# A change to a kernel

A Trainium2 kernel in raw Bass. Each change is traced through the code before it is run; then its result is given, and at the end why.

## The inputs

The reference program's inputs, by name, type and shape:

~~~text
L0_attn_x: float32 [1, 2048, 256]
L0_attn_w_qkv: float32 [768, 256]
L0_attn_w_out: float32 [256, 256]
L0_ffn_rg_w: float32 [16, 256]
L0_ffn_ru_w: float32 [16, 256]
L0_ffn_extra_scale: float32 [16]
L0_ffn_extra_bias: float32 [16]
L0_ffn_Wg: float32 [16, 176, 256]
L0_ffn_Wu: float32 [16, 176, 256]
L0_ffn_Wd: float32 [16, 256, 176]
L0_ffn_Sg: float32 [352, 256]
L0_ffn_Su: float32 [352, 256]
L0_ffn_Sd: float32 [256, 352]
L0_c: float32 [1, 256]
L0_wmod: float32 [256, 1536]
~~~

## The kernel

This version passes the check below. Parts that the changes do not touch are left out, as marked.

~~~python
from contextlib import ExitStack
import concourse.bass as bass
from concourse import mybir
P = 128
S_LEN, D = 2048, 256
HEADS, DH = 16, 16
CH = 64
KD = D // P
TILES = S_LEN // P
GROUPS = TILES // 2
NE, TOPK, FI = 16, 4, 176
FH = FI // 2
SH_I = 2 * FI
SH_K = -(-SH_I // P)
EPS = 1e-5
SCALE = 1.0 / DH ** 0.5
BIG = 2.0 ** 100
HALF = 2 * DH
VALID = 3 * HALF
MASKS = 2 * (CH - 1)
WIN = 3 * CH
CAP = S_LEN + P
STEPS = (S_LEN * TOPK + NE * (P - 1)) // P
ONE_V = 2 * DH
VC = ONE_V + 1
WIDE = 3
# ... lines 27 to 37 left out
PLACES = TOPK * S_LEN
# ... lines 39 to 46 left out
def plain(eng):
    eng.nop(nofuse=True)
# ... lines 49 to 59 left out
def runs(n, low, high=None):
    return not isinstance(n, int) or (n >= low and (high is None or n <= high))
class Chain:
    def __init__(self, eng, sem, base):
        self.eng, self.sem, self.base, self.k = eng, sem, base, 0
    def mark(self, ins):
        ins.then_inc(self.sem, 1)
        self.k += 1
        return self
    def wait(self, is_plain=False):
        self.eng.wait_ge(self.sem, self.base + self.k)
        if is_plain:
            plain(self.eng)
def three(eng, out, pairs):
    for i, (l_hi, l_lo, r_hi, r_lo) in enumerate(pairs):
        for j, (a, b) in enumerate(((l_hi, r_hi), (l_lo, r_hi), (l_hi, r_lo))):
            mm = eng.matmul(out, a, b, start=(i + j == 0), stop=(i == len(pairs) - 1 and j == 2))
    return mm
# ... lines 78 to 82 left out
        ch.mark(eng.scalar_tensor_tensor(out=a, in0=y, scalar=-0.5, in1=y, op0=ALU.mult, op1=ALU.mult)).wait()
        ch.mark(eng.tensor_tensor(b, a, v, ALU.mult)).wait()
        to = rs[:, :] if i == 2 else y
        ch.mark(eng.scalar_tensor_tensor(out=to, in0=b, scalar=1.5, in1=y, op0=ALU.add, op1=ALU.mult)).wait()
    ch.mark(eng.scalar_tensor_tensor(out=nm[:, :], in0=mv[:, :, 0], scalar=-1.0, in1=rs[:, :], op0=ALU.mult, op1=ALU.mult))
def load_queries(eng, T, g, loaded):
    for r in range(3):
        rows = T["q_scr"][g, r % 2].rearrange("m c (d h) x -> (c d) m (h x)", d=DH)
        eng.dma_start(T["QC"][r * HALF:(r + 1) * HALF].rearrange("p (m h) j x -> p m (h j x)", m=2).bitcast(F32), rows).then_inc(loaded, 16)
def load_keys(eng, T, g, par, m, loaded):
    hs = slice(m * HEADS // 2, (m + 1) * HEADS // 2)
    for r in range(3):
        rows = T["k_scr"][g, r // 2, m].rearrange("c (d h) x -> (c d) (h x)", d=DH)
        eng.dma_start(T["K2"][par][r * HALF:(r + 1) * HALF, hs, :].rearrange("p h x -> p (h x)").bitcast(F32), rows).then_inc(loaded, 16)
def send_rows(eng, T, t, par):
    for k in range(TOPK):
        eng.indirect_dma_start(T["xs_scr"], bass.IndirectOffsetOnAxis(ap=T["slot_u"][:, par, t % 2, k:k + 1], axis=0),
                               T["h2"][:, t, :], None).then_inc(T["disp"][t], 16)
def fill_up(nc, eng, A, T, low, high):
    for e in range(low, high):
        row = eng.value_load(T["pad_i"][0:1, e:e + 1])
        row = nc.s_assert_within(row, 0, NE * CAP, skip_runtime_bounds_check_because="a count of at most 2048 rows")
        eng.dma_start(T["xs_scr"][bass.ds(row, P), :], A["pads"][e * P:(e + 1) * P, :]).then_inc(T["pad_st"], 16)
def load_raw(eng, A, T, low, high, loaded):
    at = slice(low, high)
    eng.dma_start(T["raw"][:, at, 0:W_GU], A["egu"][:, at].rearrange("p e k x -> p e (k x)")).then_inc(loaded, 16)
    eng.dma_start(T["raw"][0:FH, at, W_GU:W_EXP], A["ed"][:, at].rearrange("p e k x -> p e (k x)")).then_inc(loaded, 16)
def project_qkv(nc, A, T, ctx, own):
    def sb(name, shape, dt=F32):
        return ctx.enter_context(nc.sbuf_tensor(name, shape, dt))
    def pb(name, shape):
        return ctx.enter_context(nc.psum_tensor(name, shape, F32))
    def sem(name):
        return own.enter_context(nc.semaphore(name))
    def sems(name, n):
        return [sem(f"{name}{i}") for i in range(n)]
    ident, iota_e, mod, VW, K2, MM = [T[x] for x in ("ident", "iota_e", "mod", "VW", "K2", "MM")]
# ... lines 120 to 129 left out
    c_tmp = sb("c_tmp", [P, 4, KD])
    c_col = sb("c_col", [P, KD, P])
    wmod = lent(KD, 6 * D)
    ones_f = sb("ones_f", [P, P])
    gate_a = sb("gate_a", [P, D])
    g_tmp = sb("g_tmp", [P, 3, D])
    w_raw = lent(KD, 4 * D)
    w_hl = sb("w_hl", [P, KD, 2, 3 * D], F32R)
    r_raw = sb("r_raw", [P, KD, 2 * NE])
    mk_raw = sb("mk_raw", [MASKS + 1, 2, P])
    tri_raw = sb("tri_raw", [P, 2, P])
    x_in = lent(2, 2, D)
    ln_st = sb("ln_st", [P, 2, 6])
    ln_mv = sb("ln_mv", [P, 2, 2])
    ln_nw = sb("ln_nw", [P, 4, 2])
    ln_rs = sb("ln_rs", [P, 2])
    ln_nm = sb("ln_nm", [P, 2])
    xn = lent(2, D)
# ... lines 148 to 155 stand in the diff
    c_ld, wm_ld, w_ld, k_ld, e_ld = sem("c_ld"), sems("wm_ld", 2), sem("w_ld"), sem("k_ld"), sem("e_ld")
# ... lines 157 to 168 stand in the diff
        body(0, 0, 0)
        with eng.Fori(0, GROUPS // 2 - 2) as i:
            body(2 * i + 1, 1, i)
            body(2 * i + 2, 0, i + 1)
        for g in range(GROUPS - 3, GROUPS):
            body(g, g % 2, g // 2)
    @block.sync
    def _(eng):
        eng.dma_start(c_in[:, :], A["c"]).then_inc(c_ld, 16)
        def load_in(tiles, par):
            for j, n in enumerate(tiles):
                for c in range(2):
                    src = x_t[n, c] if not isinstance(n, int) or n >= 0 else (A["x"][0:CH, :], x_t[TILES - 1, 0])[c]
                    eng.dma_start(x_in[c * CH:(c + 1) * CH, par, j, :], src).then_inc(xin_ld[par], 16)
        load_in((-1, -1), 1)
        eng.dma_start(wmod[:, :, 0:2 * D], A["wmod"][:, :, 0:2 * D]).then_inc(wm_ld[0], 16)
        load_in((0, 1), 0)
        eng.dma_start(ident[:, :], A["ident"]).then_inc(k_ld, 16)
        eng.dma_start(tri_raw[:, :, :], A["tris"]).then_inc(k_ld, 16)
        eng.dma_start(mk_raw[:, :, :], A["masks"]).then_inc(k_ld, 16)
        eng.dma_start(iota_e[:, :, :], A["iotas"]).then_inc(k_ld, 16)
        eng.dma_start(T["half"][:, :], A["halves"]).then_inc(k_ld, 16)
        eng.dma_start(T["ids"][:, :], A["ids"]).then_inc(z_st, 16)
        eng.dma_start(T["steps_c"][:, :], A["steps"]).then_inc(z_st, 16)
        eng.wait_ge(ln1_act, 2)
        load_in((2, 3), 1)
        eng.wait_ge(ln1_act, 4)
        load_in((4, 5), 0)
        def group(g, u, i):
            if runs(g, 0, GROUPS - 4):
                eng.wait_ge(ln1_act, 2 * g + 6)
                plain(eng)
                load_in((2 * g + 6, 2 * g + 7), 1 - u)
# ... lines 202 to 218 stand in the diff
    def _(eng):
        for j, w in enumerate(("wq", "wk", "wv", "wo")):
            eng.dma_start(w_raw[:, :, j * D:(j + 1) * D], A[w]).then_inc(w_ld, 16)
        eng.dma_start(wmod[:, :, 2 * D:6 * D], A["wmod"][:, :, 2 * D:6 * D]).then_inc(wm_ld[1], 16)
        eng.dma_start(r_raw[:, :, 0:NE], A["rg"]).then_inc(e_ld, 16)
        eng.dma_start(r_raw[:, :, NE:2 * NE], A["ru"]).then_inc(e_ld, 16)
        eng.dma_start(esc[:, 0, :], A["escale"].partition_broadcast(P)).then_inc(e_ld, 16)
        eng.dma_start(esc[:, 1, :], A["ebias"].partition_broadcast(P)).then_inc(e_ld, 16)
        eng.wait_ge(c_ld, 16)
        eng.activation(c_tmp[:, 0, :], c_in[:, :], ACT.Exp, scale=-1.0).then_inc(c_exp, 1)
        def normalise_x(g, par):
            eng.wait_ge(ln1_dve, L1_OPS * (g + 2))
            if runs(g, 0):
                eng.wait_ge(ln1_mod, g + 1)
            for j in range(2):
                eng.activation(xn[:, j, :], x_in[:, par, j, :], ACT.Identity, bias=ln_nm[:, j:j + 1],
                               scale=ln_rs[:, j:j + 1]).then_inc(ln1_act, 1)
        def h_hi(g, par, tiles):
            eng.wait_ge(th1_mm, g + 2)
# ... lines 238 to 244 stand in the diff
        normalise_x(-1, 1)
        normalise_x(0, 0)
        eng.wait_ge(w_ld, 64)
        eng.activation(w_hl[:, :, 0, :], w_raw[:, :, 0:3 * D], ACT.Copy).then_inc(w_hi, 1)
        h_hi(-1, 1, (1,))
# ... lines 250 to 269 stand in the diff
        for_groups(eng, group)
    @block.gpsimd
    def _(eng):
        for i in range(2):
            eng.memset(K2[i][VALID:VALID + 1, :, :].bitcast(F32), 0.0).then_inc(valid_set, 1)
        eng.wait_ge(valid_set, 2)
        eng.memset(K2[0][VALID:VALID + 1, :, 0:CH].bitcast(F32), -BIG).then_inc(valid_set, 1)
        eng.memset(T["QC"][VALID:VALID + 1, :, :, :].bitcast(F32), 1.0).then_inc(valid_set, 1)
        eng.wait_ge(valid_set, 4)
        def modulate(g):
            eng.wait_ge(ln1_act, 2 * g + 4)
            if runs(g, 0):
                eng.wait_ge(h1_ready, g + 1)
            eng.tensor_tensor(h_t[:, :, :], xn[:, :, :], mod[:, 1:2, :].broadcast_to([P, 2, D]), ALU.mult).then_inc(ln1_mod, 1)
            eng.wait_ge(ln1_mod, g + 2)
            if runs(g, 0):
                eng.wait_ge(th1_mm, g + 1)
            eng.tensor_tensor(h[:, :, :], h_t[:, :, :], mod[:, 0:1, :].broadcast_to([P, 2, D]), ALU.add).then_inc(h1_ready, 1)
# ... lines 288 to 294 stand in the diff
            last = b[:, :, 2 * CH:3 * CH]
            eng.tensor_scalar(a[:, :, 0:CH], last.bitcast(F32), 1.0, None, ALU.mult).then_inc(carry, 1)
        eng.wait_ge(mod_cp, 2)
        modulate(-1)
# ... lines 299 to 315 stand in the diff
        ch.mark(eng.reciprocal(c_tmp[:, 2, :], c_tmp[:, 1, :])).wait()
        ch.mark(eng.tensor_tensor(c_tmp[:, 3, :], c_in[:, :], c_tmp[:, 2, :], ALU.mult)).wait()
        for k in range(KD):
            eng.tensor_scalar(c_col[:, k, :], ones_f[:, :], c_tmp[:, 3, k:k + 1], None, ALU.mult).then_inc(c_col_done, 1)
        def stats(g, par, count):
            ch = Chain(eng, ln1_dve, L1_OPS * (g + 1))
            eng.wait_ge(xin_ld[par], 64 * count)
            if runs(g, 0):
                eng.wait_ge(ln1_act, 2 * g + 2)
                ch.wait()
            plain(eng)
            for j in range(2):
                ch.mark(eng.bn_stats(ln_st[:, j, :], x_in[:, par, j, :]))
            ch.wait(True)
            for j in range(2):
                ch.mark(eng.bn_aggr(ln_mv[:, j, :], ln_st[:, j, :]))
            ch.wait()
            inverse_std(eng, ch, ln_mv, ln_nw, ln_rs, ln_nm)
            assert ch.k == L1_OPS
        def h_lo(g, par, tiles):
            v = TH[par][:, :].rearrange("p (j k c q) -> p j k c q", j=2, k=KD, c=2)
            eng.wait_ge(hT_hi, 2 * g + 3)
            for j in tiles:
                eng.tensor_tensor(hT[:, par, :, 1, :, CH * (1 + j):CH * (2 + j)], v[:, j],
                                  f(hT[:, par, :, 0, :, CH * (1 + j):CH * (2 + j)]), ALU.subtract).then_inc(hT_lo, 1)
        stats(-1, 1, 1)
        stats(0, 0, 1)
        eng.wait_ge(mod_mm, 1)
        eng.tensor_scalar(mod[:, 0, :], QB[0][:, 0:D], 1.0, None, ALU.mult).then_inc(mod_cp, 1)
        eng.tensor_scalar(mod[:, 1, :], QB[0][:, D:2 * D], 1.0, None, ALU.add).then_inc(mod_cp, 1)
        eng.wait_ge(w_hi, 1)
        eng.tensor_tensor(w_hl[:, :, 1, :], w_raw[:, :, 0:3 * D], f(w_hl[:, :, 0, :]), ALU.subtract).then_inc(w_lo, 1)
        stats(1, 1, 2)
        h_lo(-1, 1, (1,))
        h_lo(0, 0, (0, 1))
        eng.wait_ge(mod_mm, 3)
        eng.tensor_scalar(mod[:, 2, :], VB[0][:, D:2 * D], 1.0, None, ALU.mult).then_inc(mod_cp, 1)
        eng.tensor_scalar(mod[:, 3, :], VB[1][:, 0:D], 1.0, None, ALU.add).then_inc(mod_cp, 1)
        for i, raw in enumerate((VB[0][:, 0:D], VB[1][:, D:2 * D])):
            ch = Chain(eng, gate_dve, 5 * i)
            if i:
                ch.wait()
            ch.mark(eng.tensor_scalar(g_tmp[:, 2, :], raw, -1.0, 0.25, ALU.mult, ALU.max))
            ch.mark(eng.tensor_scalar(g_tmp[:, 1, :], raw, 0.0, 2.0, ALU.is_ge, ALU.mult)).wait()
# ... lines 360 to 384 stand in the diff
                h_lo(g + 1, 1 - u, (0, 1))
# ... lines 386 to 392 stand in the diff
        stats(2, 0, 2)
        for_groups(eng, group)
    @block.tensor
    def _(eng):
        def modulation(b, bank):
            for k in range(KD):
                mm = eng.matmul(bank[:, :], c_col[:, k, :], wmod[:, k, 2 * D * b:2 * D * (b + 1)], start=(k == 0),
                                stop=(k == KD - 1))
            mm.then_inc(mod_mm, 1)
        def transpose_h(g, par, tiles):
            eng.wait_ge(h1_ready, g + 2)
            if runs(g, 1):
                eng.wait_ge(hT_lo, 2 * g - 1)
            for j in tiles:
                for k in range(KD):
# ... lines 408 to 413 stand in the diff
        eng.wait_ge(wm_ld[1], 16)
        modulation(1, VB[0])
        modulation(2, VB[1])
        eng.wait_ge(k_ld, 80)
        transpose_h(-1, 1, (1,))
        transpose_h(0, 0, (0, 1))
        eng.wait_ge(w_lo, 1)
        eng.wait_ge(mod_cp, 2)
        def group(g, u, i):
            eng.wait_ge(hT_lo, 2 * g + 3)
            eng.wait_ge(carry, g + 1)
            for j in range(4):
                if runs(g, 1):
                    eng.wait_ge(qk_lo, 4 * g + j - 3)
                cols = slice((j // 2) * D + (j % 2) * P, (j // 2) * D + (j % 2) * P + P)
                if j < 2:
                    dst = QB[j][:, 0:2 * P].rearrange("p (c x) -> p c x", c=2)
                    src = [[hT[:, u, k, hl, :, CH:WIN] for hl in range(2)] for k in range(KD)]
                else:
                    dst = QB[j][:, 0:2 * WIN]
                    src = [[hT[:, u, k, hl, :, :] for hl in range(2)] for k in range(KD)]
# ... lines 435 to 452 stand in the diff
        return ctx.enter_context(nc.sbuf_tensor(name, shape, dt))
    def pb(name, shape):
        return ctx.enter_context(nc.psum_tensor(name, shape, F32))
    def sem(name):
        return own.enter_context(nc.semaphore(name))
    def sems(name, n):
        return [sem(f"{name}{i}") for i in range(n)]
    ident, iota_e, mod, VW, QC, K2, MM = [T[x] for x in ("ident", "iota_e", "mod", "VW", "QC", "K2", "MM")]
    mask_key, mask_qry, tri, r_hl, esc, wo_hl = [T[x] for x in ("mask_key", "mask_qry", "tri", "r_hl", "esc", "wo_hl")]
    half = T["half"]
    Q2 = [sb(f"Q2_{i}", [VALID + 1, HEADS, 2, CH], F32R) for i in range(4)]
    x_res = sb("x_res", [P, 4, D])
    x1 = T["x1"]
    ln_st = sb("ln2_st", [P, 2, 6])
    ln_mv = sb("ln2_mv", [P, 2, 2])
    ln_nw = sb("ln2_nw", [P, 4, 2])
    ln_rs = sb("ln2_rs", [P, 2])
    ln_nm = sb("ln2_nm", [P, 2])
    neg_m = sb("neg_m", [P, 2, HEADS])
    mT = sb("mT", [HEADS, 2, P], F32R)
# ... lines 473 to 497 left out
    X, Y = pb("X", [P, 512]), pb("Y", [P, 512])
    SB = [pb(f"SB{i}", [P, 512]) for i in range(2)]
    TB = [pb(f"TB{i}", [P, 512]) for i in range(2)]
    O = pb("O", [P, 2, 512])
    first, xres_ld = sem("first"), sems("xres_ld", 4)
    q_ld, keys_ld, q_spread, kv_zero = sem("q_ld"), sems("keys_ld", 2), sem("q_spread"), sem("kv_zero")
    s_mm, s_red, mt_mm, mt_cp = sem("s_mm"), sem("s_red"), sem("mt_mm"), sem("mt_cp")
    mm_ld = sems("mm_ld", 2)
    st_mm, exp_done, pv_mm, nrm = sem("st_mm"), sem("exp_done"), sem("pv_mm"), sem("nrm")
    to_mm, oT_hi, oT_lo, out_mm, res_done = sem("to_mm"), sem("oT_hi"), sem("oT_lo"), sem("out_mm"), sem("res_done")
    ln2_dve, ln2_act, ln2_mod, h2_ready = [sem(x) for x in ("ln2_dve", "ln2_act", "ln2_mod", "h2_ready")]
    th2_mm, h2T_hi, h2T_lo = sem("th2_mm"), sem("h2T_hi"), sem("h2T_lo")
    x1_st, h2_st = sems("x1_st", 4), sems("h2_st", 2)
    r_mm, r_act, r_dve, r_pool, rank_mm, p_dve = [sem(x) for x in ("r_mm", "r_act", "r_dve", "r_pool", "rank_mm", "p_dve")]
    cnt_mm, cnt_cp, tb, col_mm, step_tab = [sem(x) for x in ("cnt_mm", "cnt_cp", "tb", "col_mm", "step_tab")]
# ... lines 513 to 516 left out
    def _(eng):
# ... lines 518 to 521 left out
        def load_res(n, t):
            if runs(n, 4):
                eng.wait_ge(res_done, n - 3)
                plain(eng)
            for c in range(2):
                eng.dma_start(x_res[c * CH:(c + 1) * CH, t, :], x_t[n, c]).then_inc(xres_ld[t], 16)
        def put_max(n, p2):
            eng.wait_ge(mt_cp, n + 1)
            plain(eng)
            if runs(n, 2):
                eng.wait_ge(st_mm, 4 * n - 4)
            eng.dma_start(MM[p2][MASKS:MASKS + 1, :].bitcast(F32).rearrange("o (h x) -> o h x", h=HEADS),
                          mT[:, p2, :].bitcast(F32)).then_inc(mm_ld[p2], 16)
        def keep_x1(n, t):
            eng.wait_ge(res_done, n + 1)
            plain(eng)
            for c in range(2):
                r = c * (S_LEN // 2) + n * CH
                eng.dma_start(T["x1_scr"][r:r + CH, :], x1[c * CH:(c + 1) * CH, t, :]).then_inc(x1_st[t], 16)
        def keep_h2(p, u):
            eng.wait_ge(h2_ready, p + 1)
            plain(eng)
            for c in range(2):
                r = c * (S_LEN // 2) + p * P
                eng.dma_start(T["h2_scr"][r:r + P, :].rearrange("(a q) d -> q a d", a=2),
                              h2[c * CH:(c + 1) * CH, 2 * u:2 * u + 2, 0:D]).then_inc(h2_st[u], 16)
        def queries_in(g):
            eng.wait_ge(q_spread, 4 * g)
            if not isinstance(g, int):
                plain(eng)
            load_queries(eng, T, g, q_ld)
        def keys_in(g, par, m):
            eng.wait_ge(st_mm, 8 * g - 10 if m == 0 else 8 * g - 8)
            plain(eng)
            load_keys(eng, T, g, par, m, keys_ld[m])
        queries_in(1)
        put_max(0, 0)
        def tile(n, t, e, i):
# ... lines 560 to 572 left out
            if isinstance(n, int) and n < 4:
# ... lines 574 to 587 left out
    def _(eng):
        def max_out(n, e, p2):
# ... lines 590 to 592 left out
            eng.activation(mT[:, p2, :], Y[0:HEADS, 0:P], ACT.Copy).then_inc(mt_cp, 1)
        def o_hi(m):
            eng.wait_ge(to_mm, m + 1)
            eng.activation(oT[:, 0, :, :], Y[:, 0:D].rearrange("p (k x) -> p k x", k=KD), ACT.Copy).then_inc(oT_hi, 1)
# ... lines 597 to 603 left out
        def h2_hi(p):
            eng.wait_ge(th2_mm, p + 1)
            eng.activation(h2T[:, 0], X[:, :].rearrange("p (a k x) -> p a k x", a=2, k=KD), ACT.Copy).then_inc(h2T_hi, 1)
# ... lines 607 to 614 left out
        def spread(n, t, c, count):
# ... lines 616 to 619 left out
            eng.activation(Q2[t][:, :, c, :], QC[:, :, t % 2, :], ACT.Copy, scale=half[0:VALID + 1, c:c + 1]).then_inc(q_spread, 1)
# ... lines 621 to 667 left out
    def _(eng):
        eng.nop(nofuse=True).then_inc(r_pool, RP_OPS)
# ... lines 670 to 672 left out
        def modulate(p, u, sent):
# ... lines 674 to 676 left out
            eng.tensor_tensor(h2t[:, :, :], xn2[:, :, :], mod[:, 3:4, :].broadcast_to([P, 2, D]), ALU.mult).then_inc(ln2_mod, 1)
# ... lines 678 to 682 left out
            eng.tensor_tensor(h2[:, 2 * u:2 * u + 2, 0:D], h2t[:, :, :], mod[:, 2:3, :].broadcast_to([P, 2, D]), ALU.add).then_inc(h2_ready, 1)
        def weights(g, n, par):
# ... lines 685 to 687 left out
            c.mark(eng.tensor_tensor(rw[:, 0], rt[:, 7, :, :], esc[:, 0:1, :].broadcast_to([P, 2, NE]), ALU.mult)).wait(True)
# ... lines 689 to 692 left out
            c.mark(eng.tensor_tensor(pl[:, 2], pl[:, 0], T["ids"][:, bass.ds(n, 2)].unsqueeze(2).broadcast_to([P, 2, NE]), ALU.add)).wait()
# ... lines 694 to 697 left out
        def dispatch(g, t, par):
            eng.wait_ge(r_pool, RP_OPS * g + 2 * RP_OPS)
            eng.wait_ge(p_dve, P_OPS * g + P_OPS)
            plain(eng)
            send_rows(eng, T, t, par)
        def tile(n, t, e, i):
            if isinstance(n, int) and n == 2:
                eng.wait_ge(st_mm, 8)
                eng.memset(K2[0][VALID:VALID + 1, :, 0:CH].bitcast(F32), 0.0).then_inc(kv_zero, 1)
# ... lines 707 to 712 left out
            elif n >= 6:
# ... lines 714 to 725 left out
    def _(eng):
# ... lines 727 to 734 left out
        def normalise(m):
# ... lines 736 to 738 left out
            v = O[:, :, 0:8 * VC].rearrange("p b (h x) -> p b h x", x=VC)
            eng.reciprocal(rden[:, :, :], v[:, :, :, ONE_V]).then_inc(nrm, 1)
            eng.wait_ge(nrm, 3 * m + 1)
            for c in range(2):
                r = slice(c * CH, (c + 1) * CH)
                eng.tensor_tensor(o_n[r, :].rearrange("p (b h d) -> p b h d", b=2, h=8), v[r, :, :, c * DH:(c + 1) * DH],
                                  rden[r, :, :].unsqueeze(3).broadcast_to([CH, 2, 8, DH]), ALU.mult).then_inc(nrm, 1)
# ... lines 746 to 756 left out
        def moments(m, tm, p):
# ... lines 758 to 762 left out
            plain(eng)
# ... lines 764 to 776 left out
        def b3(ap):
            return ap.unsqueeze(2).broadcast_to([P, 2, NE])
# ... lines 779 to 791 left out
        def route_probs(g):
# ... lines 793 to 798 left out
            c.mark(eng.tensor_tensor(rt[:, 8, :, :], rt[:, 7, :, :], esc[:, 1:2, :].broadcast_to([P, 2, NE]), ALU.add))
            assert c.k == 4
        def route_choice(g, par):
# ... lines 802 to 810 left out
            c.mark(eng.tensor_tensor(onehot[:, par], pk[:, par, :, 0:TOPK].unsqueeze(3).broadcast_to([P, 2, TOPK, NE]),
                                     iota_e[:, 0:1, :].unsqueeze(1).broadcast_to([P, 2, TOPK, NE]), ALU.is_equal)).wait()
# ... lines 813 to 818 left out
        def take_ranks(g):
# ... lines 820 to 823 left out
            eng.tensor_tensor(rank_f[:, :, :], v, iota_e[:, 1:2, :].broadcast_to([P, 2, NE]), ALU.add).then_inc(p_dve, 1)
        def place(g):
# ... lines 826 to 828 left out
            c.mark(eng.tensor_tensor(ohs[:, :, :, :], onehot[:, par], rank_f[:, :, :].unsqueeze(2).broadcast_to([P, 2, TOPK, NE]),
# ... lines 830 to 836 left out
        def steps_table():
# ... lines 838 to 841 left out
            def over(ap, outer):
                return (ap.unsqueeze(2) if outer else ap.unsqueeze(1)).broadcast_to([P, NE, NE])
# ... lines 844 to 868 left out
        eng.memset(msum[:, 0, 0, :].bitcast(F32), 0.0).then_inc(first, 1)
# ... lines 870 to 925 left out
    def _(eng):
        def keys(par, head, j):
            return K2[par][:, head, CH * j:CH * (j + 2)]
        def queries(t, head):
            return Q2[t][:, head].rearrange("p c x -> p (c x)")
        def scores(n, t, q):
# ... lines 932 to 934 left out
            bank = SB[q % 2]
            eng.matmul(bank[:, :].rearrange("p (h x) -> p h x", h=4), mask_qry[:, :],
                       mask_key[0:MASKS, :].unsqueeze(1).broadcast_to([MASKS, 4, P]), start=True, stop=True)
            for hh in range(4):
                mm = eng.matmul(bank[:, hh * P:(hh + 1) * P], queries(t, 4 * q + hh), keys(par, 4 * q + hh, j),
                                start=False, stop=True, skip_group_check=True)
            mm.then_inc(s_mm, 1)
        def scores_t(n, t, q):
# ... lines 943 to 945 left out
            bank = TB[q % 2]
            eng.matmul(bank[:, :], mask_key[:, :], MM[p2][:, 4 * P * q:4 * P * (q + 1)], start=True, stop=True)
            for hh in range(4):
                mm = eng.matmul(bank[:, hh * P:(hh + 1) * P], keys(par, 4 * q + hh, j), queries(t, 4 * q + hh),
                                start=False, stop=True, skip_group_check=True)
            mm.then_inc(st_mm, 1)
        def weigh(n, q):
            eng.wait_ge(exp_done, 4 * n + q + 1)
            for hh in range(4):
                head = 4 * q + hh
                at = (head % 8) * VC
                mm = eng.matmul(O[:, head // 8, at:at + WIDE * VC], prob[:, q, hh * P:(hh + 1) * P],
                                VW[:, bass.ds(HEADS * n + head, WIDE), :].rearrange("p h x -> p (h x)"), start=True, stop=True)
            mm.then_inc(pv_mm, 1)
        def transpose_max(n, p2):
            eng.wait_ge(s_red, 4 * n + 4)
            eng.transpose(Y[0:HEADS, 0:P], neg_m[:, p2, :], ident[:, :]).then_inc(mt_mm, 1)
        def transpose_o(m):
            eng.wait_ge(nrm, 3 * m + 3)
            for k in range(KD):
                mm = eng.transpose(Y[:, k * P:(k + 1) * P], o_n[:, k * P:(k + 1) * P], ident[:, :])
            mm.then_inc(to_mm, 1)
        def project_out(m):
            eng.wait_ge(oT_lo, m + 1)
            three(eng, Y[:, 0:D], [(oT[:, 0, k, :], oT[:, 1, k, :], wo_hl[:, k, 0, :], wo_hl[:, k, 1, :])
                                   for k in range(KD)]).then_inc(out_mm, 1)
        def transpose_h2(p, u):
            eng.wait_ge(h2_ready, p + 1)
            for a in range(2):
                for k in range(KD):
                    o = (2 * a + k) * P
                    mm = eng.transpose(X[:, o:o + P], h2[:, 2 * u + a, k * P:(k + 1) * P], ident[:, :])
            mm.then_inc(th2_mm, 1)
        def router(g):
            eng.wait_ge(h2T_lo, g + 1)
            for a in range(2):
                mm = three(eng, X[:, a * 2 * NE:(a + 1) * 2 * NE],
                           [(h2T[:, 0, a, k, :], h2T[:, 1, a, k, :], r_hl[:, k, 0, :], r_hl[:, k, 1, :]) for k in range(KD)])
            mm.then_inc(r_mm, 1)
        def ranks(g, par):
            eng.wait_ge(r_dve, R_OPS * g + R_OPS)
            for a in range(2):
                eng.matmul(X[:, a * NE:(a + 1) * NE], tri[:, 0, :], mask_e[:, par, a, :], start=True, stop=False)
                mm = eng.matmul(X[:, a * NE:(a + 1) * NE], tri[:, 1, :], msum[:, par, a, :], start=False, stop=True)
            mm.then_inc(rank_mm, 1)
        eng.nop(nofuse=True).then_inc(rank_mm, 1)
# ... lines 992 to 998 left out
        def tile(n, t, e, i):
# ... lines 1000 to 1036 left out
            if runs(n, 0, TILES - 3):
# ... lines 1038 to 1040 left out
                if isinstance(n, int) and n == 2:
# ... lines 1042 to 1062 left out
        for a in range(2):
            mm = eng.matmul(X[0:1, a * P:(a + 1) * P], entry_c[:, a:a + 1], ident[:, :], start=True, stop=True)
        mm.then_inc(col_mm, 1)
def experts_and_output(nc, A, T, out, ctx, own):
    def sb(name, shape, dt=F32):
        return ctx.enter_context(nc.sbuf_tensor(name, shape, dt))
    def pb(name, shape):
        return ctx.enter_context(nc.psum_tensor(name, shape, F32))
    def sem(name):
        return own.enter_context(nc.semaphore(name))
    def sems(name, n):
        return [sem(f"{name}{i}") for i in range(n)]
# ... lines 1075 to 1096 left out
    XT = [pb(f"XT{i}", [P, 512]) for i in range(2)]
    GU = [pb(f"GU{i}", [P, 512]) for i in range(2)]
    HT = [pb(f"HT{i}", [P, 512]) for i in range(2)]
    YP = [pb(f"YP{i}", [P, 512]) for i in range(2)]
    sgu_ld, sdn_ld, w_last = sem("sgu_ld"), sem("sdn_ld"), sem("w_last")
    w_rest, pad_st = T["w_rest"], T["pad_st"]
    sh_hi, sh_lo, sdn_gb, h_zero = sem("sh_hi"), sem("sh_lo"), sem("sdn_gb"), sem("h_zero")
    w_hi2, gu_lo, dn_lo, dn_lo_v = sem("w_hi2"), sem("gu_lo"), sem("dn_lo"), sem("dn_lo_v")
    xs_ld = sems("xs_ld", 4)
    xt_mm, xT_hi2, xT_lo2 = sem("xt_mm"), sem("xT_hi2"), sem("xT_lo2")
    gu_mm, silu, gated = sem("gu_mm"), sem("silu"), sem("gated")
    ht_mm, aT_hi, aT_lo = sem("ht_mm"), sem("aT_hi"), sem("aT_lo")
    y_mm, y_out, picked = sem("y_mm"), sem("y_out"), sem("picked")
    sent = sems("sent", 2)
    four_ld, add_ld, fold, z_fold = sems("four_ld", TILES // 2), sems("add_ld", 4), sem("fold"), sem("z_fold")
    z_late, final, o_out = sem("z_late"), sem("final"), sem("o_out")
# ... lines 1113 to 1115 left out
    def step_entry(eng, a, s, most):
        value = eng.value_load(step_i[0:1, a, bass.ds(s, 1)])
        return nc.s_assert_within(value, 0, most, skip_runtime_bounds_check_because="the table's entries are bounded where it is made")
    def gu_of(tensor, e, k):
        return tensor[:, bass.ds(e, 1), k * 2 * FI:(k + 1) * 2 * FI].rearrange("p o x -> p (o x)")
    def dn_of(tensor, e, k):
        at = W_GU if tensor is lo else 0
        return tensor[0:FH, bass.ds(e, 1), at + k * D:at + (k + 1) * D].rearrange("p o x -> p (o x)")
# ... lines 1124 to 1127 left out
    def load_add(eng, q):
        at = slice(4 * q, 4 * q + 4)
        eng.dma_start(to_add[:, at, :], T["x1_scr"].rearrange("(p n) d -> p n d", p=P)[:, at, :]).then_inc(add_ld[q], 16)
    def load_planes(eng, g):
        at = slice(2 * g, 2 * g + 2)
        eng.dma_start(planes[:, at], ys[0:PLACES, :].rearrange("(p n k) d -> p n k d", p=P, k=TOPK)[:, at]).then_inc(four_ld[g], 16)
    @block.sync
    def _(eng):
# ... lines 1136 to 1140 left out
        def load_x(s, t):
            if runs(s, 4):
                eng.wait_ge(xt_mm, s - 3)
                plain(eng)
                eng.wait_ge(picked, s - 3)
                plain(eng)
            row = step_entry(eng, 0, s, NE * CAP + 3 * P)
            eng.dma_start(x_st[:, t, :], xs[bass.ds(row, P), :]).then_inc(xs_ld[t], 16)
# ... lines 1149 to 1157 left out
        def step(s, r, i, first, last):
# ... lines 1159 to 1163 left out
        def store_out(g):
            at = slice(2 * g, 2 * g + 2)
# ... lines 1166 to 1170 left out
        for k, g in enumerate(LOADED):
# ... lines 1172 to 1175 left out
    def _(eng):
        def x_hi(w, p2):
# ... lines 1178 to 1180 left out
            eng.activation(xT[:, p2, 0, :, :], XT[p2][:, 0:D].rearrange("p (k x) -> p k x", k=KD), ACT.Copy).then_inc(xT_hi2, 1)
        def gate(w, p2, bank, width):
# ... lines 1183 to 1185 left out
            eng.activation(g_act[:, p2, 0:width], bank[:, 0:width], ACT.Silu).then_inc(silu, 1)
        def a_hi(w, p2, rows, k):
# ... lines 1188 to 1190 left out
            eng.activation(aT[0:rows, p2, 0, 0:k, :], HT[p2][0:rows, 0:k * P].rearrange("p (k x) -> p k x", k=k),
                           ACT.Copy).then_inc(aT_hi, 1)
        def split_hi(e):
            eng.activation(gu_hi[:, e, :], raw[:, e, 0:W_GU], ACT.Copy).then_inc(w_hi2, 1)
            eng.activation(dn_hi[:, e, :], raw[0:FH, e, W_GU:W_EXP], ACT.Copy).then_inc(w_hi2, 1)
        for e in range(AHEAD):
# ... lines 1197 to 1201 left out
            if e == 4:
                eng.wait_ge(sgu_ld, 16)
                eng.activation(sgu_hl[:, :, 0, :, :], sgu_raw[:, :, :, :], ACT.Copy).then_inc(sh_hi, 1)
            if e == 6:
                eng.wait_ge(sdn_gb, 1)
                eng.activation(sdn_hl[:, :, 0, :], sdn_raw[:, :, :], ACT.Copy).then_inc(sh_hi, 1)
        x_hi(0, 0)
        x_hi(1, 1)
        def pick(s, r):
            entry = step_entry(eng, 1, s, NE - 1)
            eng.activation(coef[:, r:r + 1], x_st[:, r % 4, bass.ds(D + entry, 1)], ACT.Copy)
            eng.activation(ids_st[:, r:r + 1], x_st[:, r % 4, bass.ds(IDS + entry, 1)].bitcast(I32), ACT.Copy).then_inc(picked, 1)
        for s in range(2):
            pick(s, s)
        def step(s, r, i, first, last):
# ... lines 1217 to 1219 left out
            if isinstance(s, int) and s == 1:
# ... lines 1221 to 1225 left out
            if isinstance(s, int) and AHEAD + s < NE:
# ... lines 1227 to 1240 left out
    def _(eng):
        for t in (2, 3):
            send_rows(eng, T, t, (GROUPS - 1) % 2)
        for p in range(2):
            for k in range(2):
                first = PLACES + NE * P + (2 * p + k) * P
                eng.dma_start(ys[first:first + P, :], A["pads"][0:P, 0:D]).then_inc(sent[p], 16)
# ... lines 1248 to 1255 left out
        def step(s, r, i, first, last):
            q = r // 2 % 2
            if r % 2 == 0 and runs(s, 4):
                eng.wait_ge(sent[q], 32 * i + 32)
                plain(eng)
            eng.wait_ge(y_out, s + 1)
            plain(eng)
            eng.indirect_dma_start(ys, bass.IndirectOffsetOnAxis(ap=ids_st[:, r:r + 1].bitcast(U32), axis=0), results(r % 8),
# ... lines 1264 to 1268 left out
        for n, g in enumerate(LOADED):
# ... lines 1270 to 1285 left out
    def _(eng):
# ... lines 1287 to 1290 left out
        def a_lo(w, p2, rows, k):
            eng.wait_ge(aT_hi, w + 1)
            eng.tensor_tensor(aT[0:rows, p2, 1, 0:k, :], HT[p2][0:rows, 0:k * P].rearrange("p (k x) -> p k x", k=k),
                              aT[0:rows, p2, 0, 0:k, :].bitcast(F32), ALU.subtract).then_inc(aT_lo, 1)
# ... lines 1295 to 1315 left out
        def add_kept(k, g):
            at = slice(2 * g, 2 * g + 2)
# ... lines 1318 to 1327 left out
        for e in range(AHEAD):
# ... lines 1329 to 1333 left out
            if e == 4:
                eng.wait_ge(sdn_ld, 16)
                eng.tensor_tensor(sdn_raw[:, :, :], sdn_raw[:, :, :],
                                  gb[:, :].unsqueeze(1).broadcast_to([P, SH_K, D]), ALU.mult).then_inc(sdn_gb, 1)
# ... lines 1338 to 1349 left out
        def step(s, r, i, first, last):
# ... lines 1351 to 1357 left out
            if isinstance(s, int) and AHEAD + s < NE:
                gu_low(AHEAD + s)
        for_steps(eng, step, NS)
        for n in range(TILES):
# ... lines 1362 to 1368 left out
            elif n < KEPT + 2:
# ... lines 1370 to 1382 left out
    def _(eng):
        def transpose_x(w, t, count):
            eng.wait_ge(xs_ld[t], 16 * count)
            for k in range(KD):
                mm = eng.transpose(XT[t % 2][:, k * P:(k + 1) * P], x_st[:, t, k * P:(k + 1) * P], ident[:, :])
            mm.then_inc(xt_mm, 1)
        def x_pairs(p2, k):
            return xT[:, p2, 0, k, :], xT[:, p2, 1, k, :]
        def transpose_a(w, p2, rows, blocks):
            eng.wait_ge(gated, w + 1)
            for k in range(blocks):
                mm = eng.transpose(HT[p2][0:rows, k * P:(k + 1) * P], h_act[:, p2, k * rows:(k + 1) * rows], ident[:, :])
            mm.then_inc(ht_mm, 1)
        def shared_gate_up(w, p2):
# ... lines 1397 to 1399 left out
            for u in range(2):
                mm = three(eng, GU[u][:, 0:SH_I], [x_pairs(p2, k) + (sgu_hl[:, k, 0, u, :], sgu_hl[:, k, 1, u, :]) for k in range(KD)])
            mm.then_inc(gu_mm, 1)
        def shared_down(w, p2):
            eng.wait_ge(aT_lo, w + 1)
            three(eng, YP[p2][:, 0:D], [(aT[:, p2, 0, k, :], aT[:, p2, 1, k, :], sdn_hl[:, k, 0, :], sdn_hl[:, k, 1, :])
                                        for k in range(SH_K)]).then_inc(y_mm, 1)
        def gate_up(w, p2, e):
            eng.wait_ge(xT_lo2, w + 1)
            three(eng, GU[p2][:, 0:2 * FI],
                  [x_pairs(p2, k) + (gu_of(gu_hi, e, k), gu_of(lo, e, k)) for k in range(KD)]).then_inc(gu_mm, 1)
        def down(w, p2, e):
            eng.wait_ge(aT_lo, w + 1)
            three(eng, YP[p2][:, 0:D],
# ... lines 1414 to 1420 left out
        def step(s, r, i, first, last):
            w, p2, t = s, r % 2, r % 4
            if isinstance(s, int) and s == 0:
                eng.wait_ge(sh_lo, 1)
            if isinstance(s, int) and s < 3:
                eng.wait_ge(gu_lo, s + 1)
                eng.wait_ge(dn_lo_v, s + 1)
            if isinstance(s, int) and s == 3:
# ... lines 1429 to 1431 left out
            if first:
# ... lines 1433 to 1461 left out
def program(nc, A, out):
    with ExitStack() as keep:
        T = {}
        for name, shape in (("q_scr", (GROUPS, 2, 2, 2, P, P)), ("k_scr", (GROUPS, 2, 2, 2, P, WIN)),
# ... lines 1466 to 1479 left out
        at_v, at_x1 = FIRST * W_EXP, FIRST * W_EXP + (TILES * HEADS + WIDE - 1) * VC
        T["raw"], T["lent"] = raw, flat[:, 0:at_v]
        T["VW"] = flat[:, at_v:at_x1].rearrange("p (h x) -> p h x", x=VC)
        T["x1"] = flat[:, at_x1:at_x1 + 4 * D].rearrange("p (t d) -> p t d", t=4)
        with ExitStack() as shared:
            for name, shape, dt in (("mod", [P, 4, D], F32), ("esc", [P, 2, NE], F32),
                                    ("mask_key", [MASKS + 1, P], F32R), ("mask_qry", [MASKS, P], F32R),
                                    ("tri", [P, 2, P], F32R), ("r_hl", [P, KD, 2, 2 * NE], F32R),
                                    ("wo_hl", [P, KD, 2, D], F32R), ("half", [P, 2], F32),
                                    ("QC", [VALID + 1, HEADS, 2, CH], F32R)):
                T[name] = shared.enter_context(nc.sbuf_tensor(name, shape, dt))
            for name, shape in (("K2", [VALID + 1, HEADS, WIN]),
                                ("MM", [MASKS + 1, HEADS * P])):
# ... lines 1493 to 1503 left out
def constants():
    import numpy as np
    q, r = np.arange(CH), np.arange(CH - 1)
    masks = np.zeros((MASKS + 1, 2, P), np.float32)
    masks[r, 0, r] = 1
    masks[CH - 1 + r, 0, CH + 1 + r] = 1
    masks[MASKS, 0, :] = 1
    hidden = np.concatenate([q[None, :] > r[:, None], q[None, :] <= r[:, None]], 0)
    masks[:MASKS, 1, :] = np.where(np.concatenate([hidden, hidden], 1), -BIG, 0.0)
    tris = np.zeros((P, 2, P), np.float32)
    tris[:, 0, :] = np.triu(np.ones((P, P)), 1)
    tris[:, 1, :] = 1
    halves = (np.arange(P)[:, None] // DH % 2 == np.arange(2)[None, :]).astype(np.float32)
    e = np.arange(NE, dtype=np.float32)
    iotas = np.broadcast_to(np.stack([e, e * CAP]), (P, 2, NE))
    w = np.arange(P)[:, None]
    steps = np.concatenate([w, NE * CAP + P * (w % 4), np.tile(P * e, (P, 1))], 1)
    def rows(first, n):
        r = np.zeros((n, HW), np.float32)
        r[:, IDS:HW] = np.arange(first, first + n, dtype=np.uint32).view(np.float32)[:, None]
        return r
    p = np.arange(P)
    ids = (p // CH * (S_LEN // 2) + p % CH)[:, None] + CH * np.arange(TILES)[None, :]
    return {"pads": rows(PLACES, NE * P), "spare": rows(PLACES + NE * P, 4 * P), "ids": (TOPK * ids).astype(np.float32),
            "steps": steps.astype(np.float32), "ident": np.eye(P, dtype=np.float32), "masks": masks, "tris": tris, "halves": halves,
            "iotas": np.ascontiguousarray(iotas, dtype=np.float32)}
def host_layout(x):
# ... lines 1531 to 1534 left out
    def by_dim(w):
        return np.asarray(w).reshape(2, HEADS // 2, DH, D).transpose(0, 2, 1, 3).reshape(D, D)
# ... lines 1537 to 1546 left out
    return a | constants()
# ... lines 1548 to 1559 left out
~~~

## The check

Each version is built for the chip and then run in the instruction-level simulator with its race detector on. The run must end, and the outputs must be finite and agree with the reference within bounds. A version can fail by a data race, a semaphore race, a deadlock, NaN or inf, wrong values, a read of memory that it has not written, or a refusal by the build. The simulator fills memory that was never written with NaN and refuses most reads of bytes that still belong to an earlier tile.

## Change 1, to the kernel above

~~~diff
--- before.py
+++ after.py
@@ -148,8 +148,8 @@
     h_t = lent(2, D)
     h = lent(2, D)
     hT = sb("hT", [P, 2, KD, 2, 2, WIN], F32R)
-    q_ev = sb("q_ev", [P, 2, 2, 2 * P], F32R)
-    k_ev = sb("k_ev", [P, 2, 2, 2 * WIN], F32R)
+    q_ev = [sb(f"q_ev{i}", [P, 2, 2, 2 * P], F32R) for i in range(2)]
+    k_ev = [sb(f"k_ev{i}", [P, 2, 2, 2 * WIN], F32R) for i in range(2)]
     TH = [pb(f"TH{i}", [P, 512]) for i in range(2)]
     QB = [pb(f"QB{i}", [P, 512]) for i in range(4)]
     VB = [pb(f"VB{i}", [P, 512]) for i in range(2)]
@@ -157,12 +157,13 @@
     c_exp, c_dve, c_col_done = sem("c_exp"), sem("c_dve"), sem("c_col_done")
     mod_mm, mod_cp, gate_dve = sem("mod_mm"), sem("mod_cp"), sem("gate_dve")
     w_hi, w_lo, wo_dve, wo_hi, wo_lo, cst = [sem(x) for x in ("w_hi", "w_lo", "wo_dve", "wo_hi", "wo_lo", "cst")]
-    valid_set, z_st = sem("valid_set"), sem("z_st")
+    valid_set, z_st, mm_set = sem("valid_set"), sem("z_st"), sem("mm_set")
     xin_ld = sems("xin_ld", 2)
     ln1_dve, ln1_act, ln1_mod, h1_ready = [sem(x) for x in ("ln1_dve", "ln1_act", "ln1_mod", "h1_ready")]
     th1_mm, hT_hi, hT_lo, carry = sem("th1_mm"), sem("hT_hi"), sem("hT_lo"), sem("carry")
-    qk_mm, qk_hi, qk_lo, qk_st, qk0_ld = [sem(x) for x in ("qk_mm", "qk_hi", "qk_lo", "qk_st", "qk0_ld")]
-    v_mm, v_ev = sem("v_mm"), sem("v_ev")
+    qk_mm, qk_hi, qk_lo, qk0_ld = [sem(x) for x in ("qk_mm", "qk_hi", "qk_lo", "qk0_ld")]
+    qk_st = sems("qk_st", 2)
+    v_mm, v_ev, v_moved = sem("v_mm"), sem("v_ev"), sem("v_moved")
     block = ctx.enter_context(nc.Block())
     x_t = A["x"].rearrange("(c n q) d -> n c q d", c=2, n=TILES)
     def for_groups(eng, body):
@@ -202,17 +203,12 @@
             eng.wait_ge(qk_lo, 4 * g + 4)
             plain(eng)
             eng.dma_start(q_scr[g].rearrange("l m c p x -> p (l m c) x"),
-                          q_ev[:, :, :, :].rearrange("p l m (c x) -> p (l m c) x", c=2).bitcast(F32)).then_inc(qk_st, 16)
+                          q_ev[u][:, :, :, :].rearrange("p l m (c x) -> p (l m c) x", c=2).bitcast(F32)).then_inc(qk_st[u], 16)
             eng.dma_start(k_scr[g].rearrange("l m c p x -> p (l m c) x"),
-                          k_ev[:, :, :, :].rearrange("p l m (c x) -> p (l m c) x", c=2).bitcast(F32)).then_inc(qk_st, 16)
-            if isinstance(g, int) and g in (GROUPS - 3, GROUPS - 2):
-                eng.wait_ge(qk_st, 32 * g)
-                if g == GROUPS - 3:
-                    load_queries(eng, T, 0, qk0_ld)
-                for m in range(2):
-                    load_keys(eng, T, g - (GROUPS - 3), g - (GROUPS - 3), m, qk0_ld)
+                          k_ev[u][:, :, :, :].rearrange("p l m (c x) -> p (l m c) x", c=2).bitcast(F32)).then_inc(qk_st[u], 16)
         for_groups(eng, group)
-        eng.wait_ge(qk_st, 32 * GROUPS)
+        for p in range(2):
+            eng.wait_ge(qk_st[p], 32 * (GROUPS // 2))
         eng.wait_ge(qk0_ld, 5 * LD)
         eng.wait_ge(z_st, 32)
     @block.scalar
@@ -238,7 +234,7 @@
             if runs(g, 1):
                 eng.wait_ge(carry, g)
             if runs(g, 2):
-                eng.wait_ge(v_mm, 2 * g - 2)
+                eng.wait_ge(v_mm, g)
             v = TH[par][:, :].rearrange("p (j k c q) -> p j k c q", j=2, k=KD, c=2)
             for j in tiles:
                 eng.activation(hT[:, par, :, 0, :, CH * (1 + j):CH * (2 + j)], v[:, j], ACT.Copy).then_inc(hT_hi, 1)
@@ -250,20 +246,22 @@
         h_hi(0, 0, (0, 1))
         normalise_x(1, 1)
         def group(g, u, i):
-            for j, ev in enumerate((q_ev, q_ev, k_ev, k_ev)):
-                if j == 0 and runs(g, 1):
-                    eng.wait_ge(qk_st, 32 * g)
+            for j, ev in enumerate((q_ev[u], q_ev[u], k_ev[u], k_ev[u])):
+                if j == 0 and runs(g, 2):
+                    eng.wait_ge(qk_st[u], 32 * i)
+                    plain(eng)
                 eng.wait_ge(qk_mm, 4 * g + j + 1)
                 eng.activation(ev[:, 0, j % 2, :], QB[j][:, 0:ev.shape[3]], ACT.Copy).then_inc(qk_hi, 1)
             if runs(g, 0, GROUPS - 3):
                 normalise_x(g + 2, u)
             if runs(g, 0, GROUPS - 2):
                 h_hi(g + 1, 1 - u, (0, 1))
-            for j in range(2):
-                eng.wait_ge(v_mm, 2 * g + j + 1)
+            first = isinstance(g, int) and g == 0
+            for n, bank in ((0, 1), (1, 0)) if first else ((2 * g + 1, u),):
+                eng.wait_ge(v_mm, n + 1 if first else g + 2)
                 plain(eng)
-                eng.activation(VW[:, bass.ds(HEADS * (2 * g + j), HEADS), 0:2 * DH].rearrange("p h (w d) -> p w h d", w=2),
-                               VB[j][:, :].rearrange("p (w h d) -> p w h d", w=2, h=HEADS), ACT.Copy).then_inc(v_ev, 1)
+                eng.activation(VW[:, bass.ds(HEADS * n, HEADS), 0:2 * DH].rearrange("p h (w d) -> p w h d", w=2),
+                               VB[bank][:, :].rearrange("p (w h d) -> p w h d", w=2, h=HEADS), ACT.Copy).then_inc(v_ev, 1)
             if isinstance(g, int) and g == GROUPS - 3:
                 eng.wait_ge(wo_dve, KD)
                 eng.activation(wo_hl[:, :, 0, :], w_raw[:, :, 3 * D:4 * D], ACT.Copy).then_inc(wo_hi, 1)
@@ -288,7 +286,7 @@
         def carry_on(g, par):
             eng.wait_ge(hT_lo, 2 * g + 1)
             if runs(g, 2):
-                eng.wait_ge(v_mm, 2 * g - 2)
+                eng.wait_ge(v_mm, g)
             plain(eng)
             a = hT[:, par].rearrange("p k l c x -> p (k l c) x")
             b = hT[:, 1 - par].rearrange("p k l c x -> p (k l c) x")
@@ -299,17 +297,42 @@
         modulate(0)
         carry_on(0, 0)
         modulate(1)
+        def move_values(g):
+            def window(n, low):
+                return VW[low:low + CH, bass.ds(HEADS * n, HEADS), :].rearrange("p h x -> p (h x)")
+            eng.wait_ge(v_ev, g + 2)
+            plain(eng)
+            eng.dma_start(window(2 * g, CH), window(2 * g + 1, 0)).then_inc(v_moved, 16)
+            if runs(g, 0, GROUPS - 2):
+                eng.dma_start(window(2 * g + 2, 0), window(2 * g + 1, CH)).then_inc(v_moved, 16)
         def group(g, u, i):
             if runs(g, 0, GROUPS - 2):
                 carry_on(g + 1, 1 - u)
             if runs(g, 0, GROUPS - 3):
                 modulate(g + 2)
+            if runs(g, 1):
+                move_values(g - 1)
+        eng.wait_ge(cst, 2)
         for_groups(eng, group)
+        for p in range(2):
+            eng.wait_ge(qk_st[p], 32)
+        load_queries(eng, T, 0, qk0_ld)
+        for p in range(2):
+            for m in range(2):
+                load_keys(eng, T, p, p, m, qk0_ld)
+        eng.wait_ge(k_ld, 80)
+        for i in range(2):
+            eng.tensor_copy(MM[i][0:MASKS, :].rearrange("p (h x) -> p h x", h=HEADS),
+                            mk_raw[0:MASKS, 1:2, :].broadcast_to([MASKS, HEADS, P])).then_inc(mm_set, 1)
+        move_values(GROUPS - 1)
+        eng.wait_ge(v_moved, 16 * (2 * GROUPS - 1))
     @block.vector
     def _(eng):
         def f(ap):
             return ap.bitcast(F32)
         eng.memset(ones_f[:, :], 1.0).then_inc(c_dve, 1)
+        eng.memset(VW[:, 0:TILES * HEADS, ONE_V:VC], 1.0).then_inc(cst, 1)
+        eng.memset(VW[:, TILES * HEADS:, :], 0.0).then_inc(cst, 1)
         ch = Chain(eng, c_dve, 1)
         eng.wait_ge(c_exp, 1)
         ch.mark(eng.tensor_scalar(c_tmp[:, 1, :], c_tmp[:, 0, :], 1.0, None, ALU.add)).wait()
@@ -360,25 +383,21 @@
             ch.mark(eng.tensor_tensor(g_tmp[:, 0, :], raw, g_tmp[:, 2, :], ALU.max)).wait()
             eng.scalar_tensor_tensor(out=(gate_a[:, :], T["gb"][:, :])[i], in0=g_tmp[:, 1, :], scalar=-1.0,
                                      in1=g_tmp[:, 0, :], op0=ALU.add, op1=ALU.mult).then_inc(gate_dve, 2)
-        def constants_and_out_weights():
+        def out_weights():
             eng.wait_ge(gate_dve, 5)
             for k in range(KD):
                 eng.tensor_tensor(w_raw[:, k, 3 * D:4 * D], w_raw[:, k, 3 * D:4 * D], gate_a[:, :], ALU.mult).then_inc(wo_dve, 1)
+        def constants():
             eng.wait_ge(k_ld, 80)
             eng.tensor_copy(mask_key[:, :], mk_raw[:, 0, :]).then_inc(cst, 1)
             eng.tensor_copy(mask_qry[:, :], mk_raw[0:MASKS, 1, :]).then_inc(cst, 1)
             eng.tensor_copy(tri[:, :, :], tri_raw[:, :, :]).then_inc(cst, 1)
-            for i in range(2):
-                eng.tensor_copy(MM[i][0:MASKS, :].rearrange("p (h x) -> p h x", h=HEADS),
-                                mk_raw[0:MASKS, 1:2, :].broadcast_to([MASKS, HEADS, P])).then_inc(cst, 1)
-            eng.memset(VW[:, 0:TILES * HEADS, ONE_V:VC], 1.0).then_inc(cst, 1)
-            eng.memset(VW[:, TILES * HEADS:, :], 0.0).then_inc(cst, 1)
             eng.wait_ge(e_ld, 64)
             eng.tensor_copy(r_hl[:, :, 0, :], r_raw[:, :, :]).then_inc(cst, 1)
-            eng.wait_ge(cst, 8)
+            eng.wait_ge(cst, 6)
             eng.tensor_tensor(r_hl[:, :, 1, :], r_raw[:, :, :], f(r_hl[:, :, 0, :]), ALU.subtract).then_inc(cst, 1)
         def group(g, u, i):
-            for j, ev in enumerate((q_ev, q_ev, k_ev, k_ev)):
+            for j, ev in enumerate((q_ev[u], q_ev[u], k_ev[u], k_ev[u])):
                 eng.wait_ge(qk_hi, 4 * g + j + 1)
                 eng.tensor_tensor(ev[:, 1, j % 2, :], QB[j][:, 0:ev.shape[3]], f(ev[:, 0, j % 2, :]), ALU.subtract).then_inc(qk_lo, 1)
             if runs(g, 0, GROUPS - 2):
@@ -386,7 +405,9 @@
             if runs(g, 0, GROUPS - 4):
                 stats(g + 3, 1 - u, i + 3)
             if isinstance(g, int) and g == 0:
-                constants_and_out_weights()
+                out_weights()
+            if isinstance(g, int) and g == GROUPS - 3:
+                constants()
             if isinstance(g, int) and g == GROUPS - 1:
                 eng.wait_ge(wo_hi, 1)
                 eng.tensor_tensor(wo_hl[:, :, 1, :], w_raw[:, :, 3 * D:4 * D], f(wo_hl[:, :, 0, :]), ALU.subtract).then_inc(wo_lo, 1)
@@ -408,6 +429,12 @@
                     o = (2 * j + k) * P
                     mm = eng.transpose(TH[par][:, o:o + P], h[:, j, k * P:(k + 1) * P], ident[:, :])
             mm.then_inc(th1_mm, 1)
+        def values(bank, u, rows):
+            for c in range(2):
+                mm = three(eng, bank[:, c * D:(c + 1) * D],
+                           [(hT[:, u, k, 0, c, rows], hT[:, u, k, 1, c, rows], w_hl[:, k, 0, 2 * D:3 * D], w_hl[:, k, 1, 2 * D:3 * D])
+                            for k in range(KD)])
+            mm.then_inc(v_mm, 1)
         eng.wait_ge(c_col_done, 2)
         eng.wait_ge(wm_ld[0], 16)
         modulation(0, QB[0])
@@ -435,18 +462,14 @@
                 three(eng, dst, [(w_hl[:, k, 0, cols], w_hl[:, k, 1, cols], *src[k]) for k in range(KD)]).then_inc(qk_mm, 1)
             if runs(g, 0, GROUPS - 2):
                 transpose_h(g + 1, 1 - u, (0, 1))
-            for j in range(2):
-                if runs(g, 1):
-                    eng.wait_ge(v_ev, 2 * g + j - 1)
-                elif j == 0:
-                    eng.wait_ge(mod_cp, 4)
-                    eng.wait_ge(gate_dve, 10)
-                win = slice(CH * j, CH * (j + 2))
-                for c in range(2):
-                    mm = three(eng, VB[j][:, c * D:(c + 1) * D],
-                               [(hT[:, u, k, 0, c, win], hT[:, u, k, 1, c, win], w_hl[:, k, 0, 2 * D:3 * D], w_hl[:, k, 1, 2 * D:3 * D])
-                                for k in range(KD)])
-                mm.then_inc(v_mm, 1)
+            if isinstance(g, int) and g == 0:
+                eng.wait_ge(mod_cp, 4)
+                eng.wait_ge(gate_dve, 10)
+            else:
+                eng.wait_ge(v_ev, g)
+            if isinstance(g, int) and g == 0:
+                values(VB[1], u, slice(0, 2 * CH))
+            values(VB[u], u, slice(CH, WIN))
         for_groups(eng, group)
 def attention_and_routing(nc, A, T, ctx, own):
     def sb(name, shape, dt=F32):
~~~

### Trace

1. Hunks in order.
- Buffers: `q_ev` and `k_ev` become two tensors each.
- Semaphores: `mm_set` and `v_moved` are new, and `qk_st` becomes two.
- Sync: stores read `q_ev[u]` and `k_ev[u]` and count on `qk_st[u]`. The early query and key loads leave this queue, and the end waits change.
- Scalar: `h_hi` waits `v_mm` at `g`. The ev loop waits `qk_st[u]` at `32 * i`. The VW evacuation writes windows 0 and 1 at g=0, then only window 2g+1 from `VB[u]`.
- Pool: `carry_on` waits `v_mm` at `g`. `move_values`, the loads and the MM copies are added.
- Vector: the VW memsets go first, `constants` moves to g=5, and the `cst` target falls to 6.
- Tensor: `values` runs twice at g=0 and once afterwards.

2. Space. `q_ev` is 2·2·256·4 = 4,096 bytes and `k_ev` is 2·2·384·4 = 6,144, so growth is 10,240 bytes per partition.
Visible parts:
- Raw area, by its indices about 16·1216·4 = 77,824.
- The shared set, K2 and MM: about 60,040.
- This phase's own tensors, with the growth: about 53,200.

The sum is near 191,000, against about 208 KiB = 212,992 usable by the Trainium skill's SBUF page. The kept tensors in the left-out lines are not known, but roughly 20 KB remain for them. No overflow is shown.

3. Do the values land in the right windows? hT holds 192 columns: the carried block 2g−1, then blocks 2g and 2g+1. Window 2g+1 is `slice(CH, WIN)`, so rows 0..63 are block 2g and rows 64..127 block 2g+1. Window 2g needs blocks 2g−1 and 2g.
- `window(2 * g, CH), window(2 * g + 1, 0)` copies block 2g to the upper half of window 2g.
- `window(2 * g + 2, 0), window(2 * g + 1, CH)` copies block 2g+1 to the lower half of window 2g+2, which needs exactly that block.
- Window 0's lower half is block −1, computed at g=0 by `values(VB[1], u, slice(0, 2 * CH))`.

For g=7, `runs(7, 0, 6)` is false, so window 16 is not touched. Windows 0..15 are complete.

4. `v_mm` counts. At g=0 the VB[1] group gives 1 and VB[0] gives 2; after group g the count is g+2.
- Scalar at g=0: (n=0, bank 1) waits 1 and (n=1, bank 0) waits 2. Later it waits g+2 and reads `VB[u]`. All match.
- `h_hi(g)` and `carry_on(g)` overwrite hT[par], last read by the tensor engine in group g−2, whose values end at (g−2)+2 = g. The query and key matmuls of g−2 precede these on the tensor queue, and MATMULs complete in program order by the TensorE page. Those reads are covered.

5. `v_ev` counts. g=0 gives 2, and after group g it is g+2. Tensor waits `v_ev` at g before `VB[u]`:
- g=1: VB[1] was last read by evacuation 1.
- g=2: VB[0] was last read by evacuation 2.
- g=3: VB[1] was read at g=1, count 3.
- g=7: VB[1] was read at g=5, count 7.

At g=0 the modulation reads of both banks are covered by `mod_cp` 4 and `gate_dve` 10, still ahead of both `values` calls. No two engines share a bank unordered.

6. Is `move_values` ordered with every writer of VW? It waits `v_ev` at g+2, which is group g's evacuation. For g=0 that is 2, so scalar's write of window 0 is finished before the DMA overwrites rows 64..127 with the same block. The DMA moves all VC columns, including the ones column that Vector memsets. `eng.wait_ge(cst, 2)` precedes the loop, and the first two `cst` increments are the two VW memsets, issued before any other `cst` producer on that in-order engine. The two DMAs of one call, and those of the next, write disjoint halves; sources are odd windows, written by scalar alone. Scalar writes columns 0:32 and the memset column 32, so those two are disjoint. VW starts at `at_v`, past `lent`, so the early memsets hit no lent buffer.

7. The `v_moved` total: groups 1..7 call move 0..6 with two DMAs each, 14; the tail adds one, 15. The wait is 16·(16−1) = 240, the full sum, so the DMA page's warning about shared semaphores and intermediate values does not bite.

8. `qk_st`. The waits by `32 * i`:
- g=1 (i=0): 0, trivially met; the buffer is fresh.
- g=2 (i=1): 32 on parity 0, the two stores of g=0.
- g=3 (i=1): 32 on parity 1, from g=1.
- g=5 (i=2): 64, from g=1 and 3.
- g=6 and 7 (i=3): 96, three earlier stores.

Can a later store fill the count early? Group g's store waits `qk_lo` 4g+4, which needs scalar's write after this very wait, so no parity has two groups' stores in flight. Vector writes the low half only after `qk_hi`, which follows the wait. The end waits 32·4 = 128 per parity, four groups each.

9. Moved loads. Pool waits 32 on each parity, exactly the stores of g=0 and g=1, before reading q_scr[0], k_scr[0] and k_scr[1]. `qk0_ld` gets 3 + 4·3 = 15 DMAs, as the removed code issued; sync's `5 * LD` still fits. They write rows 0..95, while the memset row is VALID = 96. Both sides are F32 through the bitcast, and plain DMA from Pool is allowed.

10. MM copies on Pool: SBUF to SBUF, no PSUM, after `k_ld` 80, the full five loads of mk_raw. `mm_set` is never waited. Does a reader come first? MM is read only in the next phase, behind the end of this block. The lines that join the phases are left out; `wo_lo` likewise ends this block with no wait printed. No reader inside the block is exposed.

11. `constants`: cst is 2 memsets + 3 copies + r_hl high = 6, and the wait is 6. `out_weights` stays at g=0, so scalar's `wo_dve` wait at g=5 is met. mask_key, tri and r_hl have no reader in this phase.

12. Deadlock? Pool group g waits for evacuation g−1 after issuing `carry_on(g+1)` and `modulate(g+2)`. Evacuation g−1 needs scalar's `normalise_x(g+1)` (ln1_mod g+2, from `modulate(g)`), `h_hi(g)` (carry g), and tensor's values of g−1. All of these come from Pool work of earlier groups. The tail waits `v_ev` 9 = 7+2. No cycle.

13. Legality of the moves. Dim 0 carries the 64 partitions, with 16·33 contiguous elements after it, and both sides have one dtype. The offset is a register in SBUF's free dimension; the Trainium skill does not say this is refused for a DMA.

14. Weighing. No fault is found. The riskiest new access is the DMA over whole windows of VW, closed by `eng.wait_ge(v_ev, g + 2)` with `eng.wait_ge(cst, 2)`. Remaining doubt lies in the unseen space total and the register-offset SBUF DMA. The forecast is a pass.

Verdict before the run: it passes the check (chance of passing: 86 in 100).

### Result

The version passed the check. It also gave the right result on a Trainium2 chip.

## Why change 1 passed

A near version failed with a semaphore race:

~~~text
SemaphoreRace: Pool (I-1515) waits for semaphore $146 v_moved >= 224, which can be met by Pool (I-534) (incremented it to 16), Pool (I-553) (incremented it to 32), Pool (I-600) (incremented it to 48), Pool (I-619) (incremented it to 64), Pool (I-534) (incremented it to 80), Pool (I-553) (incremented it to 96), Pool (I-600) (incremented it to 112), Pool (I-619) (incremented it to 128), Pool (I-634) (incremented it to 144), Pool (I-635) (incremented it to 160), Pool (I-642) (incremented it to 176), Pool (I-643) (incremented it to 192), Pool (I-646) (incremented it to 208), Pool (I-647) (incremented it to 224) and also by Pool (I-553) (incremented it to 32), Pool (I-600) (incremented it to 48), [cut]
~~~

From that version to this one:

~~~diff
--- before.py
+++ after.py
@@ -303,6 +303,5 @@
             eng.wait_ge(v_ev, g + 2)
             plain(eng)
-            if runs(g, 1):
-                eng.dma_start(window(2 * g, CH), window(2 * g + 1, 0)).then_inc(v_moved, 16)
+            eng.dma_start(window(2 * g, CH), window(2 * g + 1, 0)).then_inc(v_moved, 16)
             if runs(g, 0, GROUPS - 2):
                 eng.dma_start(window(2 * g + 2, 0), window(2 * g + 1, CH)).then_inc(v_moved, 16)
@@ -327,5 +326,5 @@
                             mk_raw[0:MASKS, 1:2, :].broadcast_to([MASKS, HEADS, P])).then_inc(mm_set, 1)
         move_values(GROUPS - 1)
-        eng.wait_ge(v_moved, 16 * 2 * (GROUPS - 1))
+        eng.wait_ge(v_moved, 16 * (2 * GROUPS - 1))
     @block.vector
     def _(eng):
~~~

The easiest place to break was the closing wait for the window moves. The rule comes from the DMA skill page: moves in flight together that share a semaphore, with no wait between them, can fill each other's count, so a value below their full sum does not tell which have landed. In the passing version `move_values` issues its first DMA on every call. Its second is skipped only at g=7. Calls 0..6 issue two each and the tail issues one: 15 DMAs, 240, and `eng.wait_ge(v_moved, 16 * (2 * GROUPS - 1))` asks for all 240.

The near version meant to skip window 0's upper half with `if runs(g, 1):` and waited for 16·14 = 224. But move 0 is issued from the first trip of the `Fori`, where g is an expression and not an int. There `runs` returns true through `not isinstance(n, int)`, so the DMA was issued anyway, and 15 moves stood against a wait for 14.

The message fits. I-534, I-553, I-600 and I-619 count twice, then six static increments follow, reaching 224. The second set starts without the first I-534, so it likely includes the tail's DMA; the cut hides that id. Issuing window 0's copy is safe: `eng.wait_ge(v_ev, g + 2)` orders it after scalar's write, and it rewrites the same block.

The trace in hindsight. Step 7 decided it: 14 + 1 DMAs, 240 = the wait. The message's 14 increments before the tail agree.

Step 6 is false in "sources are odd windows, written by scalar alone": the moves carry all 33 columns, and column 32 comes from Vector's `VW[:, 0:TILES * HEADS, ONE_V:VC]` memset. `eng.wait_ge(cst, 2)`, which the step itself quotes, orders that write, so its conclusion stands.

Step 10 is false in "the full five loads of mk_raw": the five loads on `k_ld` are ident, tri_raw, mk_raw, iota_e and half, and only one of them is mk_raw. The wait for 80 covers it all the same. Step 11 is false in that r_hl has no reader in this phase: Vector's own subtraction reads `f(r_hl[:, :, 0, :])`, ordered by `eng.wait_ge(cst, 6)`.

Step 2's total, step 9's `5 * LD` and step 10's joining of the phases rested on left-out lines. The pass settles the space and the register-offset DMA of step 13. The 96 of step 8 is six stores, from three earlier groups, and not three stores.

To carry over. When a change adds DMAs on a shared semaphore inside a loop that is partly dynamic, count the increments actually issued, treating a Python-time guard that passes anything that is not an int, such as `runs`, as true for a loop variable. Then check that the final wait equals that full sum, or that each increment it leaves out is ordered after the wait or after the increments it counts.
